# A change to a kernel

A Trainium2 kernel in Tile for eight cores. Each change is traced through the code before it is run; then its result is given, and at the end why.

## The inputs

From the reference program:

~~~python
kernel_name = 'mk_perceiver_d1_seqx_r8_c248aa'
~~~

The reference program's inputs, by name, type and shape, before any split over the cores:

~~~text
x: bfloat16 [1, 64, 512]
ctx_4096: bfloat16 [1, 6272, 512]
mask_BxSxS2_ff0: bfloat16 [1, 64, 6272]
L0_xattn_wq: bfloat16 [512, 4096]
L0_xattn_wk: bfloat16 [512, 1024]
L0_xattn_wv: bfloat16 [512, 1024]
L0_xattn_wo: bfloat16 [4096, 512]
L0_attn_w1: bfloat16 [512, 512]
L0_attn_w2: bfloat16 [512, 512]
L0_attn_b2: bfloat16 [512]
L0_attn_sparse_mask: bfloat16 [512, 512]
L0_ffn_W_res: bfloat16 [16, 512]
L0_ffn_W_pre: bfloat16 [4, 512]
L0_ffn_W_post: bfloat16 [4, 512]
L0_ffn_H_res_base: bfloat16 [4, 4]
L0_ffn_H_pre_base: bfloat16 [4]
L0_ffn_H_post_base: bfloat16 [4]
L0_ffn_gate: bfloat16 [1]
L0_ffn_W_branch: bfloat16 [128, 128]
~~~

## The kernel

This version passes the check below.

~~~python
import math
from contextlib import ExitStack
import ml_dtypes
import numpy as np
import concourse.bass as bass
from concourse import mybir
from concourse.masks import make_identity
F32 = mybir.dt.float32
BF = mybir.dt.bfloat16
ALU = mybir.AluOpType
ACT = mybir.ActivationFunctionType
AX = mybir.AxisListType
ALL = ("core_a", "core_b", "hbm")
SK = 6272
SL = SK // 8
TK = 128
NT = SL // TK
REM = SL - NT * TK
PIECES = ((0, 3), (3, 6))
COLS = ((0, 3 * TK), (3 * TK, NT * TK))
ITERS = 50
LN_EPS = 1e-5
RMS_EPS = 1.1920929e-07
SUM_HI_INV = 1.0 / 1e30
SUM_LO_INV = 1.0 / 1e-25
def input_shard_spec():
    return {
        "ctx_4096": (None, ALL, None),
        "mask_BxSxS2_ff0": (None, None, ALL),
        "L0_xattn_wq": (None, ALL),
        "L0_xattn_wo": (ALL, None),
        "L0_attn_w2": (ALL, None),
        "L0_attn_sparse_mask": (None, ALL),
    }
def _rope_tables():
    inv = 1.0 / 10000.0 ** (np.arange(0, 128, 2, dtype=np.float32) / 128.0)
    ang = np.arange(SK, dtype=np.float32)[:, None] * inv[None, :]
    c, s = np.cos(ang).T, np.sin(ang).T
    cos = np.concatenate([c, c], 0)
    sin = np.concatenate([s, -s], 0)
    return cos.astype(np.float32), sin.astype(np.float32)
def kernel(tc, ins, outs):
    nc = tc.nc
    pid = nc.sync.partition_id()
    cos, sin = _rope_tables()
    bf = ml_dtypes.bfloat16
    ktab = np.stack([np.stack([cos[:, r * SL:(r + 1) * SL], sin[:, r * SL:(r + 1) * SL]], 1) for r in range(8)])
    pos = (np.arange(8)[:, None] * SL + NT * TK + np.arange(REM)[None, :]).reshape(-1)
    rtab_d = nc.inline_tensor(np.ascontiguousarray(np.stack([cos[:, pos], sin[:, pos]], 1).astype(bf)), name="rope_r")
    ktab_d = nc.inline_tensor(ktab.astype(bf), name="rope_k")
    qs = 1.0 / math.sqrt(128.0)
    qtab = np.stack([np.tile(cos[:, None, :64], (1, 4, 1)), np.tile(sin[:, None, :64], (1, 4, 1))], 1) * qs
    qtab_d = nc.inline_tensor(np.ascontiguousarray(qtab.astype(np.float32)), name="rope_q")
    diag_d = nc.inline_tensor(np.tile(np.eye(32, dtype=np.float32), (4, 1)).astype(bf), name="diag32")
    x_in, ctx, mask = ins["x"], ins["ctx_4096"], ins["mask_BxSxS2_ff0"]
    wq, wk, wv, wo = (ins["L0_xattn_" + n] for n in ("wq", "wk", "wv", "wo"))
    with (
        tc.tile_pool(name="const", bufs=1) as cp,
        tc.tile_pool(name="work", bufs=1) as wp,
        tc.tile_pool(name="soft", bufs=3) as sp,
        tc.tile_pool(name="prob", bufs=8) as prp,
        tc.tile_pool(name="pso", bufs=1, space=bass.MemoryType.PSUM) as pso,
        ExitStack() as order,
        ExitStack() as banks,
    ):
        ps = banks.enter_context(tc.tile_pool(name="ps", bufs=3, space=bass.MemoryType.PSUM))
        x_sb = cp.tile([64, 512], BF, name="x_sb")
        ident = cp.tile([128, 128], BF, name="ident_sb")
        ctx_g = ((0, 1), (1, 2), (2, 3), (3, 6))
        ctx_sb = [cp.tile([TK, b - a, 512], BF, name=f"ctx_sb{a}") for a, b in ctx_g]
        ctx_r = cp.tile([REM, 512], BF, name="ctx_r")
        wk_sb = [cp.tile([128, 4, 256], BF, name=f"wk_sb{q}") for q in range(4)]
        wv_sb = [cp.tile([128, 4, 512], BF, name=f"wv_sb{q}") for q in range(2)]
        wkh_sb = cp.tile([128, 4, 128], BF, name="wkh_sb")
        wvh_sb = cp.tile([128, 4, 128], BF, name="wvh_sb")
        rtab_sb = cp.tile([128, 2, 128], BF, name="rtab_sb")
        wq_sb = cp.tile([128, 4, 512], BF, name="wq_sb")
        wo_sb = cp.tile([128, 4, 512], BF, name="wo_sb")
        ktab_sb = [cp.tile([128, 2, b - a], BF, name=f"ktab_sb{a}") for a, b in COLS]
        qtab_sb = cp.tile([128, 2, 4, 64], F32, name="qtab_sb")
        w1_sb = cp.tile([128, 4, 512], BF, name="w1_sb")
        w2_sb = cp.tile([64, 512], BF, name="w2_sb")
        smask_sb = cp.tile([128, 4, 64], BF, name="smask_sb")
        mask_sb = cp.tile([64, SL], BF, name="mask_sb")
        b2_sb = cp.tile([1, 512], BF, name="b2_sb")
        wf_sb = cp.tile([24, 512], BF, name="wf_sb")
        wb_sb = cp.tile([128, 128], BF, name="wb_sb")
        base_sb = cp.tile([64, 24], BF, name="base_sb")
        gate_sb = cp.tile([128, 1], BF, name="gate_sb")
        diag = cp.tile([128, 32], BF, name="diag")
        wk_r = wk.rearrange("(j p) n -> p j n", p=128)
        wv_r = wv.rearrange("(j p) n -> p j n", p=128)
        ktab_r = ktab_d[bass.ds(pid, 1), :, :, :].rearrange("o p a s -> p (o a) s")
        P0 = COLS[0][1]
        def load_ctx(k, queue=nc.sync):
            a, b = ctx_g[k]
            queue.dma_start(out=ctx_sb[k][:], in_=ctx[0, a * TK:b * TK, :].rearrange("(t p) c -> p t c", p=TK))
        make_identity(nc, ident[:])
        mhalf = cp.tile([128, 1], F32, name="mhalf")
        nc.gpsimd.memset(mhalf[:], -0.5)
        tl = cp.tile([128, 1], F32, name="tl")
        nc.vector.memset(tl[:], 0.0)
        warm_sb = cp.tile([128, 512], BF, name="warm_sb")
        nc.vector.memset(warm_sb[:], 0.0)
        load_ctx(0)
        load_ctx(1, nc.scalar)
        load_ctx(2)
        nc.scalar.dma_start(out=wk_sb[0][:], in_=wk_r[:, :, 0:256])
        nc.sync.dma_start(out=ktab_sb[0][:], in_=ktab_r[:, :, 0:P0])
        nc.scalar.dma_start(out=wk_sb[1][:], in_=wk_r[:, :, 256:512])
        nc.sync.dma_start(out=x_sb[:], in_=x_in[0])
        nc.scalar.activation(out=tl[:], in_=tl[:], func=ACT.Exp)
        for q in range(2, 4):
            nc.sync.dma_start(out=wk_sb[q][:], in_=wk_r[:, :, 256 * q:256 * q + 256])
        load_ctx(3)
        nc.sync.dma_start(out=ctx_r[:], in_=ctx[0, NT * TK:, :])
        for q in range(2):
            nc.sync.dma_start(out=wv_sb[q][:], in_=wv_r[:, :, 512 * q:512 * q + 512])
        nc.sync.dma_start(out=ktab_sb[1][:], in_=ktab_r[:, :, P0:NT * TK])
        nc.sync.dma_start(out=mask_sb[:], in_=mask[0])
        nc.sync.dma_start(out=wq_sb[:], in_=wq.rearrange("(j p) n -> p j n", p=128))
        nc.sync.dma_start(out=qtab_sb[:], in_=qtab_d[:, :, :, :])
        nc.sync.dma_start(out=wkh_sb[:], in_=wk_r[:, :, bass.ds(pid * 128, 128)])
        nc.sync.dma_start(out=wvh_sb[:], in_=wv_r[:, :, bass.ds(pid * 128, 128)])
        nc.sync.dma_start(out=rtab_sb[:], in_=rtab_d[:, :, :])
        nc.sync.dma_start(out=w2_sb[:], in_=ins["L0_attn_w2"][:, :])
        nc.sync.dma_start(out=w1_sb[:], in_=ins["L0_attn_w1"].rearrange("(j p) n -> p j n", p=128))
        nc.sync.dma_start(out=smask_sb[:], in_=ins["L0_attn_sparse_mask"].rearrange("(j p) n -> p j n", p=128))
        nc.sync.dma_start(out=wo_sb[:], in_=wo.rearrange("(h p) n -> p h n", p=128))
        nc.sync.dma_start(out=wf_sb[0:16, :], in_=ins["L0_ffn_W_res"][:, :])
        nc.sync.dma_start(out=wf_sb[16:20, :], in_=ins["L0_ffn_W_pre"][:, :])
        nc.sync.dma_start(out=wf_sb[20:24, :], in_=ins["L0_ffn_W_post"][:, :])
        nc.sync.dma_start(out=wb_sb[:], in_=ins["L0_ffn_W_branch"][:, :])
        nc.sync.dma_start(out=b2_sb[:], in_=ins["L0_attn_b2"].rearrange("(o n) -> o n", o=1))
        nc.sync.dma_start(out=base_sb[:, 0:16], in_=ins["L0_ffn_H_res_base"].rearrange("(o a) b -> o (a b)", o=1).to_broadcast([64, 16]))
        nc.sync.dma_start(out=base_sb[:, 16:20], in_=ins["L0_ffn_H_pre_base"].rearrange("(o a) -> o a", o=1).to_broadcast([64, 4]))
        nc.sync.dma_start(out=base_sb[:, 20:24], in_=ins["L0_ffn_H_post_base"].rearrange("(o a) -> o a", o=1).to_broadcast([64, 4]))
        nc.sync.dma_start(out=gate_sb[:], in_=ins["L0_ffn_gate"].rearrange("(o a) -> o a", o=1).to_broadcast([128, 1]))
        nc.sync.dma_start(out=diag[:], in_=diag_d[:, :])
        def layernorm_stats(src, tag):
            n = len(src)
            st = wp.tile([64, n, nc.vector.BN_STATS_DIM], F32, name=tag + "_st")
            mv = wp.tile([64, nc.vector.BN_AGGR_DIM], F32, name=tag + "_mv")
            rstd = wp.tile([64, 1], F32, name=tag + "_rstd")
            for k in range(n):
                nc.vector.bn_stats(out=st[:, k, :], in_=src[k])
            nc.vector.bn_aggr(out=mv[:], in_=st[:])
            nc.vector.tensor_scalar(out=rstd[:], in0=mv[:, 1:2], scalar1=1e-5, scalar2=None, op0=ALU.add)
            nc.gpsimd.tensor_tensor(out=rstd[:], in0=rstd[:], in1=mhalf[:64], op=ALU.pow)
            return mv, rstd
        turn = [0]
        def small(shape, dt, name):
            turn[0] ^= 1
            return pso.tile(shape, dt, name=name, tag=f"o_ps{turn[0]}")
        def warm(n, w=512, into=None):
            pd = ps.tile([128, 512], F32, name="pd", tag="big") if into is None else into
            for _ in range(n):
                nc.tensor.matmul(pd[:, 0:w], lhsT=warm_sb[:, 0:128], rhs=warm_sb[:, 0:w], start=True, stop=True)
        ones1 = cp.tile([1, 64], F32, name="ones1")
        nc.gpsimd.memset(ones1[:], 1.0)
        epsc = cp.tile([1, 2], F32, name="epsc")
        nc.gpsimd.memset(epsc[:, 0:1], LN_EPS)
        nc.gpsimd.memset(epsc[:, 1:2], LN_EPS * RMS_EPS)
        wfT = cp.tile([128, 4, 26], BF, name="wfT")
        nc.gpsimd.memset(wfT[:, :, 24:25], 1.0 / 512.0)
        nc.gpsimd.memset(wfT[:, :, 25:26], -1.0 / 512.0)
        ones64 = cp.tile([128, 64], BF, name="ones64")
        nc.gpsimd.memset(ones64[:], 1.0)
        meanw2 = cp.tile([128, 1], BF, name="meanw2")
        nc.vector.memset(meanw2[:], (1.0 + RMS_EPS) / 512.0)
        meanw = cp.tile([128, 128], BF, name="meanw")
        nc.gpsimd.memset(meanw[:], 1.0 / 512.0)
        onesf = cp.tile([128, 1], F32, name="onesf")
        nc.vector.memset(onesf[:], 1.0)
        onesf2 = cp.tile([128, 128], F32, name="onesf2")
        nc.gpsimd.memset(onesf2[:], 1.0)
        identf = cp.tile([128, 128], F32, name="identf")
        nc.gpsimd.tensor_copy(out=identf[:], in_=ident[:])
        avg = cp.tile([128, 128], F32, name="avg")
        nc.vector.memset(avg[:], 1.0 / 256.0)
        K_l = [cp.tile([128, 8, b - a], BF, name=f"K_l{i}") for i, (a, b) in enumerate(COLS)]
        K_all = [cp.tile([128, 8, b - a], BF, name=f"K_all{i}") for i, (a, b) in enumerate(COLS)]
        V_l = [cp.tile([TK, b - a, 8, 128], BF, name=f"V_l{i}") for i, (a, b) in enumerate(PIECES)]
        V_all = [cp.tile([TK, b - a, 8, 132], BF, name=f"V_all{i}") for i, (a, b) in enumerate(PIECES)]
        maskT_l = cp.tile([TK, 2, 3, 64], BF, name="maskT_l")
        maskT = cp.tile([TK, 2, 8, 3, 64], BF, name="maskT")
        R_l = cp.tile([128, 5, REM], BF, name="R_l")
        R_in = cp.tile([128, 5, 8, REM], BF, name="R_in")
        V_rem = cp.tile([TK, 132], BF, name="V_rem")
        M_rem = cp.tile([TK, 64], BF, name="M_rem")
        K_rem = cp.tile([128, TK], BF, name="K_rem")
        nc.gpsimd.memset(V_rem[:], 1.0)
        nc.gpsimd.memset(R_l[:], 0.0)
        aw_l = cp.tile([128, 4, 64], BF, name="aw_l")
        aw = cp.tile([128, 4, 8, 64], BF, name="aw")
        part_l = [cp.tile([128, 128], BF, name=f"part_l{k}") for k in range(2)]
        part = [cp.tile([128, 8, 128], BF, name=f"part{k}") for k in range(2)]
        for v in V_all:
            nc.gpsimd.memset(v[:, :, :, 128:132], 1.0)
        ctxT = cp.tile([128, 4, NT * TK], BF, name="ctxT")
        def ctx_t(t):
            k = min(t, 3)
            pt = ps.tile([128, 4, TK], BF, name="ptc", tag="big") if t == 2 else small([128, 4, TK], BF, "ptc")
            for j in range(4):
                nc.tensor.transpose(pt[:, j, :], ctx_sb[k][:, t - ctx_g[k][0], j * 128:(j + 1) * 128], ident[:TK, :TK])
            copy = nc.vector.tensor_copy if t in (0, 2) else nc.scalar.copy
            copy(out=ctxT[:, :, t * TK:(t + 1) * TK], in_=pt[:])
        def ctx_rem():
            pt = small([128, 4, REM], BF, "ptr")
            for j in range(4):
                nc.tensor.transpose(pt[:, j, :], ctx_r[:, j * 128:(j + 1) * 128], ident[:REM, :REM])
            nc.scalar.copy(out=R_l[:, 0:4, :], in_=pt[:])
        qT = cp.tile([128, 4, 64], BF, name="qT")
        def qproj():
            pq = small([128, 4, 64], F32, "pq")
            for h in range(4):
                for j in range(4):
                    nc.tensor.matmul(pq[:, h, :], lhsT=wq_sb[:, j, h * 128:(h + 1) * 128], rhs=xnT[:, j, :], start=(j == 0), stop=(j == 3))
            qc = wp.tile([128, 4, 64], F32, name="qc")
            nc.scalar.copy(out=qc[:], in_=pq[:])
            qa = wp.tile([128, 4, 64], F32, name="qa")
            qb = wp.tile([128, 4, 64], F32, name="qb")
            nc.gpsimd.tensor_tensor(out=qa[:], in0=qc[:], in1=qtab_sb[:, 0], op=ALU.mult)
            for lo, hi in ((0, 64), (64, 0)):
                nc.vector.tensor_tensor(out=qb[lo:lo + 64], in0=qc[hi:hi + 64], in1=qtab_sb[hi:hi + 64, 1], op=ALU.mult)
            nc.vector.tensor_tensor(out=qT[:], in0=qa[:], in1=qb[:], op=ALU.add)
        order.enter_context(tc.manual_schedule())
        warm(4)
        for t in range(3):
            ctx_t(t)
            if t:
                warm(1, 128)
        xnT = cp.tile([128, 4, 64], BF, name="xnT")
        w2T = cp.tile([128, 4, 64], BF, name="w2T")
        mv, rstd = layernorm_stats([x_sb[:]], tag="lnx")
        xn = wp.tile([64, 512], BF, name="xn")
        nc.vector.tensor_scalar(out=xn[:], in0=x_sb[:], scalar1=mv[:, 0:1], scalar2=rstd[:], op0=ALU.subtract, op1=ALU.mult)
        groups = [list(range(8))]
        shared = [R_in[:], K_all[0][:], K_all[1][:], V_all[0][:], V_all[1][:], maskT[:], aw[:], part[0][:], part[1][:]]
        with tc.collective(replica_groups=groups, shared_outs=shared, sems=9) as cc:
            s_k0, s_k1, s_v0, s_v1, s_m, s_a, s_r, *s_p = cc.sems
            def kproj(pi, hp):
                a, b = COLS[pi]
                n = b - a
                pk = ps.tile([128, 2, 512], F32, name="pk", tag="big")
                step = TK if pi == 0 and hp == 0 else n
                for c in range(0, n, step):
                    for hh in range(2):
                        for j in range(4):
                            nc.tensor.matmul(pk[:, hh, c:c + step], lhsT=wk_sb[hp][:, j, hh * 128:(hh + 1) * 128],
                                             rhs=ctxT[:, j, a + c:a + c + step], start=(j == 0), stop=(j == 3))
                kb = sp.tile([128, 2, n], BF, name="kb", tag="kb")
                k1 = sp.tile([128, 2, n], BF, name="k1", tag="k1")
                nc.scalar.copy(out=kb[:], in_=pk[:, :, 0:n])
                ct = ktab_sb[pi][:, 0:1, :].to_broadcast([128, 2, n])
                dst = K_l[pi][:, hp * 2:hp * 2 + 2, :]
                nc.vector.tensor_tensor(out=dst, in0=kb[:], in1=ct, op=ALU.mult)
                for lo, hi in ((0, 64), (64, 0)):
                    st = ktab_sb[pi][hi:hi + 64, 1:2, :].to_broadcast([64, 2, n])
                    nc.vector.tensor_tensor(out=k1[lo:lo + 64], in0=kb[hi:hi + 64], in1=st, op=ALU.mult)
                nc.vector.tensor_tensor(out=dst, in0=dst, in1=k1[:], op=ALU.add)
            def vproj_parts(t):
                pv = ps.tile([TK, 1024], F32, name="pv", tag="big")
                for hv in range(2):
                    for j in range(4):
                        nc.tensor.matmul(pv[:, hv * 512:(hv + 1) * 512], lhsT=ctxT[:, j, t * TK:(t + 1) * TK],
                                         rhs=wv_sb[hv][:, j, :], start=(j == 0), stop=(j == 3))
                    if hv == 0:
                        yield
                nc.scalar.copy(out=V_l[t // 3][:, t % 3, :, :], in_=pv[:].rearrange("p (h d) -> p h d", h=8))
            def vproj(t):
                for _ in vproj_parts(t):
                    pass
            def remainder_tile():
                px = R_in[:].rearrange("p j r k -> p j (r k)")
                pr = ps.tile([128, 2, 512], F32, name="pr", tag="big")
                for j in range(4):
                    nc.tensor.matmul(pr[:, 0, 0:TK], lhsT=wkh_sb[:, j, :], rhs=px[:, j, :], start=(j == 0), stop=(j == 3))
                for j in range(4):
                    nc.tensor.matmul(pr[:, 1, 0:TK], lhsT=px[:, j, :], rhs=wvh_sb[:, j, :], start=(j == 0), stop=(j == 3))
                pmr = small([TK, 128], BF, "pmr")
                nc.tensor.transpose(pmr[:], px[:, 4, :], ident[:])
                kb = wp.tile([128, TK], BF, name="kbr")
                k1 = wp.tile([128, TK], BF, name="k1r")
                nc.scalar.copy(out=kb[:], in_=pr[:, 0, 0:TK])
                nc.scalar.copy(out=V_rem[:, 0:128], in_=pr[:, 1, 0:TK])
                nc.scalar.copy(out=M_rem[:], in_=pmr[:, 0:64])
                nc.gpsimd.tensor_tensor(out=K_rem[:], in0=kb[:], in1=rtab_sb[:, 0, :], op=ALU.mult)
                for lo, hi in ((0, 64), (64, 0)):
                    nc.gpsimd.tensor_tensor(out=k1[lo:lo + 64], in0=kb[hi:hi + 64], in1=rtab_sb[hi:hi + 64, 1, :], op=ALU.mult)
                nc.gpsimd.tensor_tensor(out=K_rem[:], in0=K_rem[:], in1=k1[:], op=ALU.add)
            def send_k(pi):
                return cc.remote_dma_broadcast_einops(K_all[pi][:], K_l[pi][:], remote_sem=(s_k0, s_k1)[pi], rearrange="R p S k -> S p R k")
            def send_v(pi):
                return cc.remote_dma_broadcast_einops(V_all[pi][:, :, :, 0:128], V_l[pi][:], remote_sem=(s_v0, s_v1)[pi], rearrange="R p t S d -> S p t R d")
            incs = {}
            for hp in range(4):
                kproj(0, hp)
                if hp == 2:
                    ctx_t(3)
                    ctx_t(4)
            ctx_t(5)
            ctx_rem()
            incs[0] = send_k(0)
            vproj(0)
            for hp in range(4):
                kproj(1, hp)
                if hp == 1:
                    turned = ps.tile([128, 1024], BF, name="turned", tag="big")
                    for n, (src, t) in enumerate([(mask_sb, t) for t in range(NT)] + [(xn, j) for j in range(4)] + [(w2_sb, j) for j in range(4)]):
                        nc.tensor.transpose(turned[:, 64 * n:64 * n + 64], src[:, t * 128:(t + 1) * 128], ident[:64, :64])
                    for dst, a, b in ((maskT_l[:].rearrange("p a t q -> p (a t q)"), 0, NT), (xnT[:].rearrange("p j t -> p (j t)"), NT, NT + 4), (w2T[:].rearrange("p j t -> p (j t)"), NT + 4, NT + 8)):
                        nc.scalar.copy(out=dst, in_=turned[:, 64 * a:64 * b])
                    nc.gpsimd.tensor_copy(out=R_l[0:64, 4, :], in_=mask_sb[:, NT * TK:])
                    incs[4] = cc.remote_dma_broadcast_einops(R_in[:], R_l[:], remote_sem=s_r, repeat="R p j k -> S p j R k")
                    inc_m = cc.remote_dma_broadcast_einops(maskT[:], maskT_l[:], remote_sem=s_m, repeat="R p a t q -> S p a R t q")
                if hp == 2:
                    qproj()
            incs[1] = send_k(1)
            vproj(1)
            vproj(2)
            cc.wait_inc(s_k0, incs[0], acquire=[K_all[0][:]])
            rm = wp.tile([128, 2], F32, name="rm")
            for hp in range(2):
                pc = small([128, TK], F32, f"pc{hp}")
                nc.tensor.matmul(pc[:], lhsT=qT[:, 2 * hp:2 * hp + 2, :], rhs=K_all[0][:, 0, 0:TK], start=True, stop=True)
                nc.vector.reduce_max(out=rm[:, hp:hp + 1], in_=pc[:], axis=AX.X)
            incs[2] = send_v(0)
            negc = cp.tile([128, 1], F32, name="negc")
            gl = [(pi, [divmod(4 * g + i, 3) for i in range(4)], g) for pi in range(2) for g in range(6)] + [None]
            LAST = len(gl) - 1
            def scores(grp):
                if grp is None:
                    keys, mk = [K_rem[:]], M_rem[:].unsqueeze(1)
                else:
                    pi, tiles, g = grp
                    keys = [K_all[pi][:, r, t * TK:(t + 1) * TK] for r, t in tiles]
                    mk = maskT[:, pi].rearrange("p r t q -> p (r t) q")[:, 4 * g:4 * g + 4, :]
                nt = len(keys)
                s_ps = ps.tile([TK, nt, 256], F32, name="s_ps", tag="big")
                for t in range(nt):
                    nc.tensor.matmul(s_ps[:, t, :], lhsT=keys[t], rhs=qT[:], start=True, stop=True)
                sm = sp.tile([TK, nt, 4, 64], F32, name="sm", tag="sm")
                nc.vector.tensor_tensor(out=sm[:], in0=s_ps[:].rearrange("p t (h q) -> p t h q", h=4), in1=mk.unsqueeze(2).to_broadcast([TK, nt, 4, 64]), op=ALU.add)
                p = prp.tile([TK, nt, 256], BF, name="p", tag="p")
                def exp():
                    nc.scalar.activation(out=p[:], in_=sm[:].rearrange("p t h q -> p t (h q)"), func=ACT.Exp, bias=negc[:TK], scale=1.0)
                return p, exp
            def av(i, grp, p):
                values = [V_rem[:, 0:129]] if grp is None else [V_all[grp[0]][:, t, r, 0:129] for r, t in grp[1]]
                for t, v in enumerate(values):
                    for hp in range(2):
                        nc.tensor.matmul(o_ps[hp][:, 0:129], lhsT=p[:, t, hp * 128:(hp + 1) * 128], rhs=v,
                                         start=(i == 0 and t == 0), stop=(i == LAST and t == len(values) - 1))
            ready = []
            pending = []
            def more():
                if len(ready) < len(gl):
                    if len(ready) == 6:
                        cc.wait_inc(s_k1, incs[1], acquire=[K_all[1][:]])
                    p, exp = scores(gl[len(ready)])
                    ready.append(p)
                    pending.append(exp)
            def flush():
                while pending:
                    pending.pop(0)()
            def exact_attention(project):
                def masked(keys, mk):
                    nt = len(keys)
                    s_ps = ps.tile([TK, nt, 256], F32, name="s_ps", tag="big")
                    for t in range(nt):
                        nc.tensor.matmul(s_ps[:, t, :], lhsT=keys[t], rhs=qT[:], start=True, stop=True)
                    sm = sp.tile([TK, nt, 4, 64], F32, name="sm", tag="sm")
                    nc.vector.tensor_tensor(out=sm[:], in0=s_ps[:].rearrange("p t (h q) -> p t h q", h=4), in1=mk.unsqueeze(2).to_broadcast([TK, nt, 4, 64]), op=ALU.add)
                    return sm[:].rearrange("p t h q -> p t (h q)")
                def piece(pi, r):
                    keys = [K_all[pi][:, bass.ds(r, 1), t * TK:(t + 1) * TK].rearrange("p o k -> p (o k)") for t in range(3)]
                    return masked(keys, maskT[:, pi, bass.ds(r, 1), :, :].rearrange("p o t q -> p (o t) q"))
                def remainder():
                    return masked([K_rem[:]], M_rem[:].unsqueeze(1))
                def highest(smf, nt):
                    for t in range(nt):
                        nc.vector.tensor_tensor(out=top[:], in0=top[:], in1=smf[:, t, :], op=ALU.max)
                def weigh(smf, values):
                    nt = len(values)
                    nc.vector.tensor_tensor(out=smf, in0=smf, in1=mall[:].unsqueeze(1).to_broadcast([TK, nt, 256]), op=ALU.subtract)
                    p = prp.tile([TK, nt, 256], BF, name="p", tag="p")
                    nc.scalar.activation(out=p[:], in_=smf, func=ACT.Exp)
                    for t, v in enumerate(values):
                        for hp in range(2):
                            nc.tensor.matmul(o_ps[hp][:, 0:129], lhsT=p[:, t, hp * 128:(hp + 1) * 128], rhs=v, start=False, stop=False)
                top = wp.tile([TK, 256], F32, name="top")
                nc.vector.memset(top[:], -3.0e38)
                with tc.For_i(0, 8, 1) as r:
                    for pi in range(2):
                        highest(piece(pi, r), 3)
                highest(remainder(), 1)
                m2 = wp.tile([128, 2], F32, name="m2")
                tt = ps.tile([128, 2, TK], F32, name="tt", tag="big")
                for hp in range(2):
                    nc.tensor.matmul(tt[:, hp, :], lhsT=top[:, 128 * hp:128 * hp + 128], rhs=identf[:TK, :TK], start=True, stop=True)
                nc.vector.tensor_reduce(out=m2[:], in_=tt[:], axis=AX.X, op=ALU.max)
                mb = ps.tile([TK, 2, 128], F32, name="mb", tag="big")
                mall = wp.tile([TK, 256], F32, name="mall")
                for hp in range(2):
                    dm = wp.tile([128, 128], F32, name="dm", tag="dm")
                    nc.vector.tensor_scalar(out=dm[:], in0=identf[:], scalar1=m2[:, hp:hp + 1], scalar2=None, op0=ALU.mult)
                    nc.tensor.matmul(mb[:, hp, :], lhsT=onesf2[:, 0:TK], rhs=dm[:], start=True, stop=True)
                nc.vector.tensor_copy(out=mall[:], in_=mb[:].rearrange("p a b -> p (a b)"))
                for hp in range(2):
                    nc.tensor.matmul(o_ps[hp][:, 0:129], lhsT=warm_sb[:, 0:128], rhs=warm_sb[:, 0:129], start=True, stop=False)
                with tc.For_i(0, 8, 1) as r:
                    for pi in range(2):
                        weigh(piece(pi, r), [V_all[pi][:, t, bass.ds(r, 1), 0:129].rearrange("p o d -> p (o d)") for t in range(3)])
                weigh(remainder(), [V_rem[:, 0:129]])
                for hp in range(2):
                    nc.tensor.matmul(o_ps[hp][:, 0:129], lhsT=warm_sb[:, 0:128], rhs=warm_sb[:, 0:129], start=False, stop=True)
                project(False)
            v3 = vproj_parts(3)
            next(v3)
            cc.wait_inc(s_m, inc_m, acquire=[maskT[:]])
            more()
            pcm = small([128, 2], F32, "pcm")
            nc.tensor.matmul(pcm[:], lhsT=avg[:], rhs=rm[:], start=True, stop=True)
            nc.vector.tensor_reduce(out=negc[:], in_=pcm[:], axis=AX.X, op=ALU.add, negate=True)
            next(v3, None)
            pw = small([128, 4, 64], F32, "pw")
            for s in range(4):
                for j in range(4):
                    nc.tensor.matmul(pw[:, s, :], lhsT=w1_sb[:, j, s * 128:(s + 1) * 128], rhs=w2T[:, j, :], start=(j == 0), stop=(j == 3))
            aw_f = wp.tile([128, 4, 64], F32, name="aw_f")
            aw_h = wp.tile([128, 4, 64], BF, name="aw_h")
            aw_m = wp.tile([128, 64], F32, name="aw_m")
            nc.vector.tensor_tensor(out=aw_f[:], in0=pw[:], in1=smask_sb[:], op=ALU.mult)
            nc.gpsimd.tensor_copy(out=aw_h[:], in_=aw_f[:])
            flush()
            more()
            eg = wp.tile([128, 1], F32, name="eg")
            g1 = wp.tile([128, 1], F32, name="g1")
            gg = cp.tile([128, 1], F32, name="gg")
            omg = cp.tile([128, 1], F32, name="omg")
            nc.scalar.activation(out=eg[:], in_=gate_sb[:], func=ACT.Exp, scale=-1.0)
            nc.gpsimd.tensor_scalar(out=g1[:], in0=eg[:], scalar1=1.0, scalar2=None, op0=ALU.add)
            nc.vector.reciprocal(out=gg[:], in_=g1[:])
            nc.gpsimd.tensor_scalar(out=omg[:], in0=gg[:], scalar1=-1.0, scalar2=1.0, op0=ALU.mult, op1=ALU.add)
            base = cp.tile([64, 24], F32, name="base")
            nc.gpsimd.tensor_copy(out=base[:], in_=base_sb[:])
            cc.wait_inc(s_r, incs[4], acquire=[R_in[:]])
            flush()
            more()
            pam = small([128, 64], F32, "pam")
            for s in range(4):
                nc.tensor.matmul(pam[:], lhsT=meanw[:], rhs=aw_h[:, s, :], start=(s == 0), stop=(s == 3))
            nc.scalar.copy(out=aw_m[:], in_=pam[:])
            flush()
            v4, v5 = vproj_parts(4), vproj_parts(5)
            for v in (v4, v5):
                if v is v5:
                    remainder_tile()
                next(v)
                more()
                next(v, None)
                flush()
                more()
                flush()
            incs[3] = send_v(1)
            nc.gpsimd.tensor_tensor(out=aw_l[:], in0=aw_f[:], in1=aw_m[:].unsqueeze(1).to_broadcast([128, 4, 64]), op=ALU.subtract)
            inc_a = cc.remote_dma_broadcast_einops(aw[:], aw_l[:], remote_sem=s_a, repeat="R p s t -> S p s R t")
            o_ps = [pso.tile([128, 512], F32, name=f"o_ps{i}", tag=f"o_ps{i}") for i in range(2)]
            cc.wait_inc(s_v0, incs[2], acquire=[V_all[0][:]])
            for i, grp in enumerate(gl):
                if i == 6:
                    cc.wait_inc(s_v1, incs[3], acquire=[V_all[1][:]])
                av(i, grp, ready[i])
                more()
                flush()
            def project(check):
                OT = [wp.tile([128, 2, 64], BF, name=f"OT{i}", tag=f"OT{i}") for i in range(2)]
                rec = wp.tile([128, 2], F32, name="rec", tag="rec")
                on = [wp.tile([128, 128], BF, name=f"on{i}", tag=f"on{i}") for i in range(2)]
                bad = None
                for hp in range(2):
                    nc.vector.reciprocal(out=rec[:, hp:hp + 1], in_=o_ps[hp][:, 128:129])
                nc.scalar.mul(out=on[1][:], in_=o_ps[1][:, 0:128], mul=rec[:, 1:2])
                nc.vector.tensor_scalar(out=on[0][:], in0=o_ps[0][:, 0:128], scalar1=rec[:, 0:1], scalar2=None, op0=ALU.mult)
                if check:
                    inside = wp.tile([128, 2], F32, name="inside")
                    outside = wp.tile([128, 2], F32, name="outside")
                    nc.vector.tensor_scalar(out=inside[:], in0=rec[:], scalar1=SUM_HI_INV, scalar2=SUM_LO_INV, op0=ALU.max, op1=ALU.min)
                    nc.vector.tensor_tensor(out=outside[:], in0=inside[:], in1=rec[:], op=ALU.not_equal)
                warm(2, 256)
                for hp in range(2):
                    pt = ps.tile([128, 128], BF, name=f"pto{hp}", tag="big")
                    nc.tensor.transpose(pt[:], on[hp][:], ident[:])
                    copy = nc.scalar.copy if hp else nc.vector.tensor_copy
                    copy(out=OT[hp][:], in_=pt[:].rearrange("p (h q) -> p h q", h=2))
                if check:
                    pg = ps.tile([1, 2], F32, name="pg", tag="big")
                    nc.tensor.matmul(pg[:], lhsT=onesf[:], rhs=outside[:], start=True, stop=True)
                    bad = wp.tile([1, 1], mybir.dt.int32, name="bad")
                    with nc.allow_low_precision("a count of at most 256"):
                        nc.vector.tensor_reduce(out=bad[:], in_=pg[:], axis=AX.X, op=ALU.add)
                pp = [ps.tile([128, 2, 64], F32, name=f"pp{k}", tag="big") for k in range(2)]
                for k in range(2):
                    for c in range(2):
                        for h in range(4):
                            nc.tensor.matmul(pp[k][:, c, :], lhsT=wo_sb[:, h, 256 * k + 128 * c:256 * k + 128 * c + 128], rhs=OT[h // 2][:, h % 2, :], start=(h == 0), stop=(h == 3))
                warm(2)
                nc.vector.tensor_copy(out=part_l[0][:], in_=pp[0][:].rearrange("p c t -> p (c t)"))
                nc.scalar.copy(out=part_l[1][:], in_=pp[1][:].rearrange("p c t -> p (c t)"))
                return bad
            bad = project(True)
            engines = [mybir.EngineType.PE, mybir.EngineType.DVE, mybir.EngineType.Activation, mybir.EngineType.Pool, mybir.EngineType.SP]
            nbad = nc.values_load(bad[0:1, 0:1], engines=engines, min_val=0, max_val=256)
            with tc.If(nbad > 0, preferred_fallthrough_block=True):
                exact_attention(project)
            inc_p = [cc.remote_dma_broadcast_einops(part[k][:], part_l[k][:], remote_sem=s_p[k], repeat="R p f -> S p R f") for k in range(2)]
            banks.close()
            pt1 = banks.enter_context(tc.tile_pool(name="pt1", bufs=1, space=bass.MemoryType.PSUM))
            def bank(shape, name, tag, dt=F32):
                return pt1.tile(shape, dt, name=name, tag=f"bank{tag}")
            pwf = bank([128, 4, 24], "pwf", 0, BF)
            for j in range(4):
                nc.tensor.transpose(pwf[:, j, :], wf_sb[:, j * 128:(j + 1) * 128], ident[:24, :24])
            nc.vector.tensor_copy(out=wfT[:, :, 0:24], in_=pwf[:])
            nc.scalar.activation(out=tl[:], in_=tl[:], func=ACT.Gelu)
            x1p = [small([128, 2, 64], F32, f"x1p{k}") for k in range(2)]
            for c in range(4):
                nc.tensor.matmul(x1p[c // 2][:, c % 2, :], lhsT=x_sb[:, 128 * c:128 * c + 128], rhs=ident[:64, :64], start=(c % 2 == 0), stop=False)
            pl = bank([64, 512], "pl", 0)
            ms = bank([128, 512], "ms", 1)
            pu = bank([128, 4, 64], "pu", 4)
            for s in range(4):
                nc.tensor.matmul(pu[:, s, :], lhsT=b2_sb[:, 128 * s:128 * s + 128], rhs=ones64[0:1, :], start=(s == 0), stop=False)
            nc.tensor.matmul(ms[:64, 0:1], lhsT=ones1[:], rhs=epsc[:, 0:1], start=True, stop=False)
            pcs = bank([64, 2, 128], "pcs", 2)
            for s in range(4):
                nc.tensor.matmul(pcs[:, 0, 0:24], lhsT=ones64[:], rhs=wfT[:, s, 0:24], start=(s == 0), stop=(s == 3))
            nc.tensor.matmul(pcs[:, 1, :], lhsT=ones64[:], rhs=wb_sb[:], start=True, stop=True)
            csum = cp.tile([64, 2, 128], F32, name="csum")
            nc.scalar.copy(out=csum[:, 0, 0:24], in_=pcs[:, 0, 0:24])
            nc.scalar.copy(out=csum[:, 1, :], in_=pcs[:, 1, :])
            py = [bank([64, 256], f"py{o}", 2 + o) for o in range(2)]
            pd = bank([128, 512], "pd2", 5)
            warm(1, into=pd)
            cc.wait_inc(s_a, inc_a, acquire=[aw[:]])
            x1b = [wp.tile([128, 2, 64], BF, name=f"x1b{k}") for k in range(2)]
            x1q = [wp.tile([128, 2, 64], BF, name=f"x1q{k}") for k in range(2)]
            def sum_of(k):
                for r in range(8):
                    nc.tensor.matmul(x1p[k][:].rearrange("p c t -> p (c t)"), lhsT=ident[:], rhs=part[k][:, r, :], start=False, stop=(r == 7))
                nc.vector.tensor_copy(out=x1b[k][:], in_=x1p[k][:])
                nc.scalar.activation(out=x1q[k][:], in_=x1p[k][:], func=ACT.Square)
            def mean_of(k):
                for c in range(2):
                    nc.tensor.matmul(pl[:, 28:29], lhsT=x1b[k][:, c, :], rhs=meanw[:, 0:1], start=(k == 0 and c == 0), stop=(k == 1 and c == 1))
            def square_of(k):
                for c in range(2):
                    nc.tensor.matmul(ms[:64, 0:1], lhsT=x1q[k][:, c, :], rhs=meanw[:, 0:1], start=False, stop=(k == 1 and c == 1))
            def sparse(s, o):
                nc.tensor.matmul(py[o][:], lhsT=x1b[s // 2][:, s % 2, :], rhs=aw[:, s, 4 * o:4 * o + 4, :].rearrange("p r t -> p (r t)"), start=(s == 0), stop=(s == 3))
            cc.wait_inc(s_p[0], inc_p[0], acquire=[part[0][:]])
            sum_of(0)
            cc.wait_inc(s_p[1], inc_p[1], acquire=[part[1][:]])
            sum_of(1)
            mean_of(0)
            sparse(0, 0)
            sparse(0, 1)
            sparse(1, 0)
            mean_of(1)
            square_of(0)
            sparse(1, 1)
            square_of(1)
            for o in range(2):
                sparse(2, o)
                sparse(3, o)
        m1 = wp.tile([64, 1], F32, name="m1")
        rs1 = wp.tile([64, 1], F32, name="rs1")
        nc.scalar.activation(out=m1[:], in_=pl[:, 28:29], func=ACT.Square)
        nc.vector.tensor_scalar(out=rs1[:], in0=ms[:64, 0:1], scalar1=m1[:], scalar2=LN_EPS, op0=ALU.subtract, op1=ALU.max)
        nc.gpsimd.tensor_tensor(out=rs1[:], in0=rs1[:], in1=mhalf[:64], op=ALU.pow)
        nc.tensor.matmul(ms[:64, 256:257], lhsT=ones1[:], rhs=epsc[:, 1:2], start=True, stop=False)
        warm(2, into=pd)
        yb = [wp.tile([64, 256], BF, name=f"yb{o}") for o in range(2)]
        for o in range(2):
            nc.scalar.copy(out=yb[o][:], in_=py[o][:])
        dr = wp.tile([64, 64], BF, name="dr")
        nc.vector.tensor_scalar(out=dr[:], in0=ident[:64, :64], scalar1=rs1[:], scalar2=None, op0=ALU.mult)
        ge = [wp.tile([128, 2, 64], F32, name=f"ge{k}") for k in range(2)]
        x2b = [wp.tile([128, 2, 64], BF, name=f"x2b{k}") for k in range(2)]
        x2q = [wp.tile([128, 2, 64], BF, name=f"x2q{k}") for k in range(2)]
        x2t = [wp.tile([128, 2, 64], F32, name=f"x2t{k}") for k in range(2)]
        for k in range(2):
            for c in range(2):
                nc.tensor.matmul(pu[:, 2 * k + c, :], lhsT=yb[k][:, 128 * c:128 * c + 128], rhs=dr[:], start=False, stop=(k == 1 and c == 1))
        warm(2, into=pd)
        for k in range(2):
            nc.scalar.activation(out=ge[k][:], in_=pu[:, 2 * k:2 * k + 2, :], func=ACT.Gelu)
        for k in range(2):
            nc.vector.tensor_tensor(out=x2b[k][:], in0=x1p[k][:], in1=ge[k][:], op=ALU.add)
        for k in range(2):
            nc.vector.tensor_tensor(out=x2q[k][:], in0=x2b[k][:], in1=x2b[k][:], op=ALU.mult)
        nc.scalar.activation(out=tl[:], in_=tl[:], func=ACT.Exp)
        for s in range(4):
            nc.tensor.matmul(pl[:, 0:26], lhsT=x2b[s // 2][:, s % 2, :], rhs=wfT[:, s, :], start=(s == 0), stop=(s == 3))
        for s in range(4):
            nc.tensor.matmul(ms[:64, 256:257], lhsT=x2q[s // 2][:, s % 2, :], rhs=meanw2[:, 0:1], start=False, stop=(s == 3))
        mm = wp.tile([64, 2], F32, name="mm")
        q2 = wp.tile([64, 1], F32, name="q2")
        var2 = wp.tile([64, 1], F32, name="var2")
        sc2 = wp.tile([64, 1], F32, name="sc2")
        rstd2 = wp.tile([64, 1], F32, name="rstd2")
        lg = wp.tile([64, 24], F32, name="lg")
        nc.vector.tensor_copy(out=mm[:], in_=pl[:, 24:26])
        nc.vector.tensor_tensor(out=q2[:], in0=mm[:, 0:1], in1=mm[:, 1:2], op=ALU.mult)
        nc.vector.tensor_scalar(out=var2[:], in0=ms[:64, 256:257], scalar1=q2[:], scalar2=LN_EPS * RMS_EPS, op0=ALU.add, op1=ALU.max)
        nc.gpsimd.tensor_tensor(out=sc2[:], in0=var2[:], in1=mhalf[:64], op=ALU.pow)
        nc.vector.scalar_tensor_tensor(out=lg[:], in0=csum[:, 0, 0:24], scalar=mm[:, 1:2], in1=pl[:, 0:24], op0=ALU.mult, op1=ALU.add)
        for k in range(2):
            nc.vector.tensor_tensor(out=x2t[k][:], in0=x1p[k][:], in1=ge[k][:], op=ALU.add)
        pz = bank([64, 4, 128], "pz", 2)
        for n in range(4):
            nc.tensor.matmul(pz[:, n, :], lhsT=x2b[n // 2][:, n % 2, :], rhs=wb_sb[:], start=True, stop=True)
        zq = wp.tile([64, 4, 128], F32, name="zq")
        x2 = wp.tile([64, 512], F32, name="x2")
        nc.scalar.copy(out=zq[:], in_=pz[:])
        x2l = [wp.tile([128, 2, 64], BF, name=f"x2l{k}") for k in range(2)]
        for k in range(2):
            nc.gpsimd.tensor_tensor(out=x2l[k][:], in0=x2t[k][:], in1=x2b[k][:], op=ALU.subtract)
        L = wp.tile([64, 4, 4], F32, name="L")
        T = wp.tile([64, 9, 4], F32, name="T")
        mx = wp.tile([64, 4], F32, name="mx")
        nc.vector.scalar_tensor_tensor(out=L[:].rearrange("p a b -> p (a b)"), in0=lg[:, 0:16], scalar=sc2[:], in1=base[:, 0:16], op0=ALU.mult, op1=ALU.add)
        nc.vector.tensor_reduce(out=mx[:], in_=L[:], axis=AX.X, op=ALU.max)
        nc.vector.tensor_tensor(out=T[:, 0:4], in0=L[:], in1=mx[:].unsqueeze(2).to_broadcast([64, 4, 4]), op=ALU.subtract)
        nc.vector.tensor_reduce(out=T[:, 8, :], in_=T[:, 0:4].rearrange("p i j -> p j i"), axis=AX.X, op=ALU.max)
        nc.vector.tensor_tensor(out=T[:, 4:8], in0=T[:, 0:4], in1=T[:, 8:9, :].to_broadcast([64, 4, 4]), op=ALU.subtract)
        EK = wp.tile([64, 5, 4], BF, name="EK")
        nc.scalar.activation(out=EK[:], in_=T[:, 4:9], func=ACT.Exp, scale=10.0)
        pra = bank([128, 2, 4], "pra", 3)
        prb = bank([128, 2, 5], "prb", 4)
        for g in range(2):
            sel = ident[:64, 32 * g:32 * g + 32]
            for i in range(4):
                nc.tensor.matmul(pra[32 * i:32 * i + 32, g, :], lhsT=sel, rhs=EK[:, 0:4, i], start=True, stop=True, tile_position=(0, 32 * i))
        for g in range(2):
            sel = ident[:64, 32 * g:32 * g + 32]
            for i in range(4):
                nc.tensor.matmul(prb[32 * i:32 * i + 32, g, 4:5], lhsT=sel, rhs=EK[:, 4:5, i], start=True, stop=True, tile_position=(0, 32 * i))
        for g in range(2):
            sel = ident[:64, 32 * g:32 * g + 32]
            for i in range(4):
                nc.tensor.matmul(prb[32 * i:32 * i + 32, g, 0:4], lhsT=sel, rhs=EK[:, i, :], start=True, stop=True, tile_position=(0, 32 * i))
        KA = wp.tile([128, 2, 4, 32], BF, name="KA")
        KB = [wp.tile([128, 4, 32], BF, name=f"KB{g}") for g in range(2)]
        vb = [wp.tile([128, 1], BF, name=f"vb{g}") for g in range(2)]
        va = [wp.tile([128, 1], BF, name=f"va{g}") for g in range(2)]
        dg = diag[:].unsqueeze(1).to_broadcast([128, 4, 32])
        for g in range(2):
            nc.vector.tensor_tensor(out=KA[:, g], in0=pra[:, g, 0:4].unsqueeze(2).to_broadcast([128, 4, 32]), in1=dg, op=ALU.mult)
        prs = wp.tile([128, 2, 4], F32, name="prs")
        v0 = wp.tile([128, 2], BF, name="v0")
        nc.scalar.copy(out=v0[:], in_=prb[:, :, 4])
        nc.scalar.copy(out=prs[:], in_=prb[:, :, 0:4])
        nc.gpsimd.tensor_tensor(out=KB[0][:], in0=prs[:, 0].unsqueeze(2).to_broadcast([128, 4, 32]), in1=dg, op=ALU.mult)
        nc.vector.tensor_tensor(out=KB[1][:], in0=prs[:, 1].unsqueeze(2).to_broadcast([128, 4, 32]), in1=dg, op=ALU.mult)
        r_a = [bank([128, 2], f"r_a{g}", g) for g in range(2)]
        r_b = [small([128, 2], F32, f"r_b{g}") for g in range(2)]
        af = wp.tile([128, 2], F32, name="af")
        bl = [wp.tile([128, 1], F32, name=f"bl{g}") for g in range(2)]
        def step(r, lhsT, src, dst):
            for g in range(2):
                nc.tensor.matmul(r[g], lhsT=lhsT(g), rhs=src[g], start=True, stop=True)
                with nc.allow_low_precision("scaling vectors feed bf16 matmuls"):
                    nc.vector.reciprocal(out=dst[g], in_=r[g])
        KAt = wp.tile([128, 2, 32, 4], BF, name="KAt")
        nc.gpsimd.tensor_copy(out=KAt[:], in_=KA[:].rearrange("p g i t -> p g t i"))
        def lA(g):
            return KA[:, g].rearrange("p i t -> p (i t)")
        def lAt(g):
            return KAt[:, g].rearrange("p t i -> p (t i)")
        def lB(g):
            return KB[g][:].rearrange("p i t -> p (i t)")
        acc = wp.tile([64, 4, 128], F32, name="acc")
        accs = wp.tile([128, 2, 128], F32, name="accs")
        hs = wp.tile([128, 2, 128], BF, name="hs")
        def side():
            h2 = wp.tile([64, 512], BF, name="h2")
            sc = {n: wp.tile([64, 2], F32, name=f"sc_{n}") for n in ("g", "o")}
            px = bank([64, 4, 128], "px", 5)
            for n in range(4):
                for k, half in enumerate((x2b, x2l)):
                    nc.tensor.matmul(px[:, n, :], lhsT=half[n // 2][:, n % 2, :], rhs=ident[:], start=(k == 0), stop=(k == 1))
                    yield
            nc.scalar.copy(out=x2[:], in_=px[:].rearrange("p n c -> p (n c)"))
            mr = wp.tile([64, 1], F32, name="mr")
            nc.gpsimd.tensor_scalar(out=rstd2[:], in0=var2[:], scalar1=LN_EPS * (1.0 - RMS_EPS), scalar2=None, op0=ALU.add)
            nc.gpsimd.tensor_tensor(out=rstd2[:], in0=rstd2[:], in1=mhalf[:64], op=ALU.pow)
            nc.gpsimd.tensor_tensor(out=mr[:], in0=mm[:, 1:2], in1=rstd2[:], op=ALU.mult)
            for n, f in (("g", gg), ("o", omg)):
                nc.gpsimd.tensor_tensor(out=sc[n][:, 0:1], in0=rstd2[:], in1=f[:64], op=ALU.mult)
                nc.gpsimd.tensor_tensor(out=sc[n][:, 1:2], in0=mr[:], in1=f[:64], op=ALU.mult)
            nc.scalar.activation(out=h2[:], in_=x2[:], func=ACT.Identity, bias=sc["g"][:, 1:2], scale=sc["g"][:, 0:1])
            L2 = wp.tile([64, 2, 4], F32, name="L2")
            m2 = wp.tile([64, 2], F32, name="m2")
            E = wp.tile([64, 2, 4], F32, name="E")
            rs = wp.tile([64, 2], F32, name="rs")
            H = wp.tile([64, 2, 4], F32, name="H")
            nc.vector.scalar_tensor_tensor(out=L2[:].rearrange("p a b -> p (a b)"), in0=lg[:, 16:24], scalar=sc2[:], in1=base[:, 16:24], op0=ALU.mult, op1=ALU.add)
            yield
            nc.vector.tensor_reduce(out=m2[:], in_=L2[:], axis=AX.X, op=ALU.max)
            yield
            nc.vector.tensor_tensor(out=L2[:], in0=L2[:], in1=m2[:].unsqueeze(2).to_broadcast([64, 2, 4]), op=ALU.subtract)
            nc.scalar.activation(out=E[:], in_=L2[:], func=ACT.Exp)
            yield
            yield
            nc.vector.tensor_reduce(out=rs[:], in_=E[:], axis=AX.X, op=ALU.add)
            yield
            nc.vector.reciprocal(out=rs[:], in_=rs[:])
            yield
            nc.vector.tensor_tensor(out=H[:], in0=E[:], in1=rs[:].unsqueeze(2).to_broadcast([64, 2, 4]), op=ALU.mult)
            yield
            zs = wp.tile([64, 4, 128], F32, name="zs")
            for n in range(4):
                nc.scalar.mul(out=zs[:, n, :], in_=zq[:, n, :], mul=H[:, 0, n:n + 1])
            ym = wp.tile([64, 128], F32, name="ym")
            nc.scalar.mul(out=ym[:], in_=csum[:, 1, :], mul=mr[:])
            y = wp.tile([64, 128], F32, name="y")
            ya = wp.tile([64, 2, 128], F32, name="ya")
            nc.gpsimd.tensor_tensor(out=ya[:], in0=zs[:, 0:2], in1=zs[:, 2:4], op=ALU.add)
            nc.gpsimd.tensor_tensor(out=y[:], in0=ya[:, 0], in1=ya[:, 1], op=ALU.add)
            nc.gpsimd.tensor_scalar(out=y[:], in0=y[:], scalar1=rstd2[:], scalar2=None, op0=ALU.mult)
            nc.gpsimd.tensor_tensor(out=y[:], in0=y[:], in1=ym[:], op=ALU.add)
            yd = wp.tile([64, 4, 128], F32, name="yd")
            hb = wp.tile([64, 512], F32, name="hb")
            hbx = wp.tile([64, 512], F32, name="hbx")
            nc.scalar.activation(out=hb[:], in_=x2[:], func=ACT.Identity, bias=sc["o"][:, 1:2], scale=sc["o"][:, 0:1])
            for n in range(4):
                nc.scalar.mul(out=yd[:, n, :], in_=y[:], mul=H[:, 1, n:n + 1])
            nc.gpsimd.tensor_tensor(out=hbx[:], in0=hb[:], in1=x2[:], op=ALU.add)
            nc.gpsimd.tensor_tensor(out=acc[:].rearrange("p n c -> p (n c)"), in0=hbx[:], in1=yd[:].rearrange("p n c -> p (n c)"), op=ALU.add)
            for g in range(2):
                for i in range(4):
                    nc.sync.dma_start(out=hs[32 * i:32 * i + 32, g, :], in_=h2[32 * g:32 * g + 32, i * 128:i * 128 + 128])
            for g in range(2):
                nc.sync.dma_start(out=accs[:, g, :], in_=acc[32 * g:32 * g + 32])
        work = side()
        for it in range(ITERS):
            last = it == ITERS - 1
            step([r[:, 0:1] for r in r_a], lA, [v0[:, g:g + 1] for g in range(2)] if it == 0 else [v[:] for v in vb], [v[:] for v in va])
            step([r[:, 0:1] for r in r_b], lB, [v[:] for v in va], [v[:] for v in (bl if last else vb)])
            next(work, None)
        for g in range(2):
            nc.tensor.matmul(r_a[g][:, 1:2], lhsT=lAt(g), rhs=vb[g][:], start=True, stop=True)
        po = [bank([128, 128], f"po{g}", 2 + g) for g in range(2)]
        hsb = [wp.tile([128, 128], BF, name=f"hsb{g}") for g in range(2)]
        ob = wp.tile([128, 2, 128], BF, name="ob")
        nc.vector.tensor_scalar(out=hsb[0][:], in0=hs[:, 0], scalar1=bl[0][:], scalar2=None, op0=ALU.mult)
        nc.vector.tensor_scalar(out=hsb[1][:], in0=hs[:, 1], scalar1=bl[1][:], scalar2=None, op0=ALU.mult)
        for g in range(2):
            nc.vector.reciprocal(out=af[:, g:g + 1], in_=r_a[g][:, 1:2])
        for g in range(2):
            nc.tensor.matmul(po[g][:], lhsT=lAt(g), rhs=hsb[g][:], start=True, stop=True)
            nc.vector.scalar_tensor_tensor(out=ob[:, g], in0=po[g][:], scalar=af[:, g:g + 1], in1=accs[:, g], op0=ALU.mult, op1=ALU.add)
            nc.sync.dma_start(out=outs[0][0].flatten().rearrange("(g p c) -> p g c", g=2, c=128)[:, g], in_=ob[:, g])
~~~

## The check

Each version is built for the chip and then run in the instruction-level simulator with its race detector on. The run must end, and the outputs must be finite and agree with the reference within bounds. A version can fail by a data race, a semaphore race, a deadlock, NaN or inf, wrong values, a read of memory that it has not written, or a refusal by the build. The simulator fills memory that was never written with NaN and refuses most reads of bytes that still belong to an earlier tile. Tile gives a tile its slot at its first write; tiles of one tag take their slots in the order in which the code first writes them, while other ready work may be reordered; a deadlock over slots is found when the kernel is built. The race detector takes semaphore waits and drains, with what follows from them, as order. Queue order serves between TensorE's matmuls and transposes, except in the row-tile case below; on another engine it does not order a compute instruction's write after an earlier compute instruction's read, whatever the distance. It also counts as data races, when nothing orders them, two engines on one PSUM bank and 32-partition quadrant, reads included; two matmuls from different row tiles of one tiling mode into one bank and quadrant; and two Pool instructions in which different Q7 cores both read or both write the same 16 partitions, the cores being counted from each operand's start partition. A wait on an engine's compute instruction covers its earlier compute instructions. Most reads of SBUF or PSUM bytes last written under another tensor's name are refused, padding included.

## Change 1, to the kernel above

~~~diff
--- before.py
+++ after.py
@@ -455,8 +455,6 @@
             flush()
             v4, v5 = vproj_parts(4), vproj_parts(5)
             for v in (v4, v5):
-                if v is v5:
-                    remainder_tile()
                 next(v)
                 more()
                 next(v, None)
@@ -469,6 +467,8 @@
             o_ps = [pso.tile([128, 512], F32, name=f"o_ps{i}", tag=f"o_ps{i}") for i in range(2)]
             cc.wait_inc(s_v0, incs[2], acquire=[V_all[0][:]])
             for i, grp in enumerate(gl):
+                if i == 2:
+                    remainder_tile()
                 if i == 6:
                     cc.wait_inc(s_v1, incs[3], acquire=[V_all[1][:]])
                 av(i, grp, ready[i])
~~~

### Trace

1. The diff has two hunks.
 - Hunk 1 removes `remainder_tile()` from the `v4, v5` loop, where it ran before `next(v5)`. It touched `pr` (pool `ps`, tag `big`), `pmr` (pool `pso`, tag `o_ps0` or `o_ps1`), and `K_rem`, `V_rem`, `M_rem`, `kbr`, `k1r`.
 - Hunk 2 adds the same call in the attention loop at `i == 2`, after `o_ps` has been created and before `av(2, ...)`.

2. Waits tied to the moved block: it reads `R_in`, and `cc.wait_inc(s_r, incs[4], acquire=[R_in[:]])` stays well before both places. No wait was removed with it. `rtab_sb`, `wkh_sb` and `wvh_sb` are loaded once at the start. The inputs are in order at the new place.

3. Do the consumers still come after the producers? `more()` runs once after the `s_m` wait, once after the gate exponent and once after the `s_r` wait, giving `ready` = 3. The `v4` trip adds two (5) and the `v5` trip two (7). In the attention loop, i=0 makes entry 7, i=1 entry 8, and i=2 entry 9 after the moved call. `gl` has 12 groups plus `None`, so `None` is entry 12, made at i=5. That is the first read of `K_rem` and `M_rem`, three trips after they are written. `V_rem[:, 0:129]` is read only by `av(12, None, ...)`. Each read follows its write, with column 128 set by the memset to 1.0.

4. Tag `big`: does `pr` fit? `[128, 2, 512]` F32 is 4 KiB per partition, two banks, the same as `s_ps` with `nt` = 4. Three slots make six banks, and `pso` holds the other two. At i=2 the earlier `s_ps` tiles are consumed by the DVE add into `sm`, which needs no `pr`, so a slot comes free. This place closes.

5. Which slot does `pmr` ask for? `small` flips `turn` and takes `o_ps{turn}`. The calls in order: `ctx_t(0)` 1, `ctx_t(1)` 0 (t=2 uses `ps`), `ctx_t(3)` 1, `ctx_t(4)` 0, `ctx_t(5)` 1, `ctx_rem` 0, `qproj` 1, `pc0` 0, `pc1` 1, `pcm` 0, `pw` 1, `pam` 0, `pmr` 1. So `pmr` has tag `o_ps1`, in a pool with `bufs=1`. The order of `small` calls is unchanged by the move, so the later parity is unchanged too.

6. Who holds `o_ps1` at that moment? `o_ps = [pso.tile([128, 512], F32, name=f"o_ps{i}", tag=f"o_ps{i}") for i in range(2)]` uses the same two tags. A slot is taken at the first write, which for both is `nc.tensor.matmul(o_ps[hp][:, 0:129], ...)` in `av(0, ...)`, with `start=True`. That is trip i=0, two trips before the moved call. Previously `pmr` was written and copied to `M_rem` before that first write; now it comes after.

7. Can `o_ps[1]` be released before the `pmr` transpose? Its later accessors are the matmuls of `av(2)` through `av(12)`, `project(True)` with `reciprocal` and `nc.scalar.mul(out=on[1][:], in_=o_ps[1][:, 0:128], ...)`, and the `exact_attention` body. All lie after `nc.tensor.transpose(pmr[:], px[:, 4, :], ident[:])` in the code, under `tc.manual_schedule()`. The slot for `pmr` needs those accesses finished.

8. Could reordering break the wait? The last accumulation, `av(12, None, ready[12])`, reads `p` from `exp()`, which reads `sm`, formed with `M_rem[:].unsqueeze(1)`. `M_rem` is written by `nc.scalar.copy(out=M_rem[:], in_=pmr[:, 0:64])`, which reads `pmr`. So `pmr` waits for the release of `o_ps[1]`, that release waits for `av(12)`, and `av(12)` waits for `pmr`. The cycle holds in the data itself, in any order, since the other tag `o_ps0` is not offered to `pmr`.

9. Could it instead fail by overwriting the bank? The slot allocator issues the slot only after release, so the transpose never lands on the live accumulator; no race or stale read is reached.

10. Weighing: readiness order, inputs and tag `big` are sound. The single slot of `o_ps1` is requested while its holder depends on the requester. The cycle is certain on every schedule and concerns slots, so a deadlock found during the build is forecast.

Verdict before the run: it deadlocks (chance of passing: 3 in 100).

### Result

The version deadlocked.

~~~text
concourse.bass_interp.DeadlockException: Deadlock detected!
Tile pmr_724 (needed by I-725, InstMatmult from kernel.py::282) is waiting for a slot of tag 'o_ps1' of pool 'pso' (bufs=1); all of that tag's slots are held by o_ps1_679.
If the tiles on a line above must be live at the same time, raise bufs= for their tag or give some of them another tag.
Core 0, ins I-730, InstTensorCopy from kernel.py::287 deadlocked waiting for instruction I-725, InstMatmult from kernel.py::282 to complete in instruction I-730
Core 0, ins I-735, InstMatmult from kernel.py::353 deadlocked waiting for instruction I-725, InstMatmult from kernel.py::282 to start in instruction I-735
Core 0, ins I-736, InstMatmult from kernel.py::353 deadlocked waiting for instruction I-735, InstMatmult from kernel.py::353 to start in instruction I-736
Core 0, ins I-737, InstMatmult from kernel.py::353 deadlocked waiting for instruction I-735, InstMatmult from kernel.py::353 to start in instruction I-737
Core 0, ins I-740, InstMatmult from kernel.py::353 deadlocked waiting for instruction I-738, InstMatmult from kernels/tile
~~~

## Trying a fix

Steps 6 to 8 found this: pmr_724, written by I-725, waits for tag 'o_ps1' (bufs=1), held by o_ps1_679. I-730, the copy to `M_rem`, waits for I-725. The message is cut at I-740. `pmr` needs a slot outside `pso`; tag `big` recycles.

~~~diff
--- before.py
+++ after.py
@@ -279,5 +279,5 @@
                 for j in range(4):
                     nc.tensor.matmul(pr[:, 1, 0:TK], lhsT=px[:, j, :], rhs=wvh_sb[:, j, :], start=(j == 0), stop=(j == 3))
-                pmr = small([TK, 128], BF, "pmr")
+                pmr = ps.tile([TK, 128], BF, name="pmr", tag="big")
                 nc.tensor.transpose(pmr[:], px[:, 4, :], ident[:])
                 kb = wp.tile([128, TK], BF, name="kbr")
~~~

At i == 2 the older `big` tiles are score tiles whose DVE adds do not need `pmr`, so a slot comes free; `pr` and `pmr` take two of three and end with scalar copies. PSUM stays at eight banks. One `small` call fewer swaps the tags of `x1p` and `r_b`, but each pair still uses both tags after `o_ps` is finished. A hidden ordering fault among the moved Pool instructions is the remaining, small risk. Chance of passing: 92 in 100.

The patched version passed the check.

The run confirms that taking `pmr` from tag `big` cures the deadlock with the call kept at `i == 2`, and shows no second fault; the patched version was not run on a chip. No wait is written into the code, but a second of the three `big` slots is taken beside `pr`: `pmr` waits for the tile that held its slot before, and a later tile of that tag waits for the copy to `M_rem`. Making only the mask transpose and its copy to `M_rem` before `av(0, ...)` would be another place to mend, untested.

## Why change 1 failed

The rule that decides the case is Tile's: a slot is taken at a tile's first write and kept until every accessor is done. With `bufs=1`, once a holder has taken the slot, the tag cannot serve a tile on which any of the holder's remaining accessors depends. The printed lines show that TensorE order ties them as well: I-735, a matmul of `av`, waits for I-725 to start. Before the change the call stood ahead of `next(v5)`, so `pmr` was written and copied out before `av(0, ...)` first wrote `o_ps`.

On a chip. The build stops while the instructions are being ordered, so no program exists and nothing reaches a chip.

The trace in hindsight. The forecast was right, and by the real cause. Steps 5 to 8 decided it, and the cycle that they describe holds. The reason at the end of step 8, that `o_ps0` is not offered to `pmr`, is not needed: `o_ps[0]` holds that slot from `av(0, ...)` on, and its release waits for `av(12)` too. Step 3 is false in two places. The first is that `more()` runs "once after the gate exponent". In the code `flush()` and `more()` stand before `eg` and its `ACT.Exp`. The counts are unaffected: 3 before the `v4, v5` loop, 7 after it, and index 12 made at i=5. The second is that `V_rem[:, 0:129]` is "read only by" `av(12, None, ...)`: `weigh(remainder(), [V_rem[:, 0:129]])` in `exact_attention` reads it too, but later, so the order of write and read still holds. The result settles step 9's alternative of an overwritten accumulator: the request for the slot is never granted. The patched version passed with the call still at `i == 2`, which bears out step 2 on the inputs and step 4 on tag `big`: the place was sound and only the tag of `pmr` was at fault.

To carry over. When a call that allocates from a `bufs=1` tag is moved past the first write of a long-lived tile of that tag, count which tag it draws and check whether any access that the holder still has to make depends on the moved call's output or stands behind it in an engine's queue.
